# Rescheduling the second query projection and the output transpose around the shared PSUM bank in the latent-attention loop

A Trainium2 kernel in raw Bass, reviewed for correctness before it was run.

## The reference

~~~python
import numpy as np
import jax
import jax.numpy as jnp
def _softmax(x, axis=-1):
    return jax.nn.softmax(x, axis=axis)
def _gelu(x):
    return jax.nn.gelu(x, approximate=True)
def _silu(x):
    return jax.nn.silu(x)
def _sigmoid(x):
    return jax.nn.sigmoid(x)
def _layernorm(x, axis=-1, eps=1e-05):
    m = jnp.mean(x, axis=axis, keepdims=True)
    v = jnp.var(x, axis=axis, keepdims=True)
    return (x - m) / jnp.sqrt(v + eps)
def _scatter_add(tgt, idx, src, axis=0):
    return tgt.at[idx].add(src)
def _segment_sum(src, seg, n):
    return jax.ops.segment_sum(src, seg, n)
kernel_name = 'mk_seq_postln_d2_jaxref_r8_54e96c'
def setup_inputs(seed: int=0):
    np.random.seed(seed)
    _w = jnp.asarray
    def _L0_attn_setup():
        import jax, jax.numpy as jnp
        import numpy as np
        D_MODEL, N_HEADS, LATENT, ROPE = (512, 128, 64, 64)
        HEAD_DIM = D_MODEL // N_HEADS
        B, S = (2, 128)
        key = jax.random.key(seed)
        ks = jax.random.split(key, 9)
        def w(k, i, o):
            return jax.random.normal(k, (i, o), dtype=jnp.float32) * (1.0 / np.sqrt(i))
        return {'x': jax.random.normal(ks[0], (B, S, D_MODEL), dtype=jnp.float32), 'Wq_down': w(ks[1], D_MODEL, LATENT), 'Wq_up': w(ks[2], LATENT, N_HEADS * HEAD_DIM), 'Wq_rope': w(ks[3], D_MODEL, N_HEADS * ROPE), 'Wkv_down': w(ks[4], D_MODEL, LATENT), 'Wk_up': w(ks[5], LATENT, N_HEADS * HEAD_DIM), 'Wv_up': w(ks[6], LATENT, N_HEADS * HEAD_DIM), 'Wk_rope': w(ks[7], D_MODEL, ROPE), 'Wo': w(ks[8], N_HEADS * HEAD_DIM, D_MODEL)}
    _L0_attn_in = _L0_attn_setup()
    def _L0_ffn_setup():
        import jax, jax.numpy as jnp
        import numpy as np
        DIM = 512
        HID = 1376
        R = 16
        SCALING = 32.0 / 16.0
        def _lora_linear(x, w, a, b):
            base = jnp.einsum('bsd,od->bso', x, w)
            low = jnp.einsum('bsr,or->bso', jnp.einsum('bsd,rd->bsr', x, a), b)
            return base + low * SCALING
        key = jax.random.key(seed)
        ks = jax.random.split(key, 10)
        s_in = 1.0 / np.sqrt(DIM)
        s_hid = 1.0 / np.sqrt(HID)
        return {'x': jax.random.normal(ks[0], (4, 256, DIM), jnp.float32), 'w1': jax.random.normal(ks[1], (HID, DIM), jnp.float32) * s_in, 'w3': jax.random.normal(ks[2], (HID, DIM), jnp.float32) * s_in, 'w2': jax.random.normal(ks[3], (DIM, HID), jnp.float32) * s_hid, 'lora_A1': jax.random.normal(ks[4], (R, DIM), jnp.float32) * s_in, 'lora_B1': jax.random.normal(ks[5], (HID, R), jnp.float32) * 0.02, 'lora_A3': jax.random.normal(ks[6], (R, DIM), jnp.float32) * s_in, 'lora_B3': jax.random.normal(ks[7], (HID, R), jnp.float32) * 0.02, 'lora_A2': jax.random.normal(ks[8], (R, HID), jnp.float32) * s_hid, 'lora_B2': jax.random.normal(ks[9], (DIM, R), jnp.float32) * 0.02}
    _L0_ffn_in = _L0_ffn_setup()
    def _L1_attn_setup():
        import jax, jax.numpy as jnp
        import numpy as np
        NUM_HEADS = 32
        NUM_KV_HEADS = 8
        HEAD_DIM = 128
        ROPE_THETA = 10000.0
        def _rope_cos_sin(seq_len, head_dim, dtype):
            inv_freq = 1.0 / ROPE_THETA ** (jnp.arange(0, head_dim, 2, dtype=jnp.float32) / head_dim)
            t = jnp.arange(seq_len, dtype=jnp.float32)
            freqs = jnp.outer(t, inv_freq)
            emb = jnp.concatenate([freqs, freqs], axis=-1)
            return (jnp.cos(emb).astype(dtype), jnp.sin(emb).astype(dtype))
        def _rotate_half(x):
            h = x.shape[-1] // 2
            return jnp.concatenate([-x[..., h:], x[..., :h]], axis=-1)
        def _apply_rope(x, cos, sin):
            return x * cos[None, None] + _rotate_half(x) * sin[None, None]
        key = jax.random.key(seed)
        ks = jax.random.split(key, 5)
        B, S, H = (1, 256, 512)
        return {'hidden_states': jax.random.normal(ks[0], (B, S, H), dtype=jnp.float32), 'Wq': jax.random.normal(ks[1], (H, NUM_HEADS * HEAD_DIM), dtype=jnp.float32) * 0.02, 'Wk': jax.random.normal(ks[2], (H, NUM_KV_HEADS * HEAD_DIM), dtype=jnp.float32) * 0.02, 'Wv': jax.random.normal(ks[3], (H, NUM_KV_HEADS * HEAD_DIM), dtype=jnp.float32) * 0.02, 'Wo': jax.random.normal(ks[4], (NUM_HEADS * HEAD_DIM, H), dtype=jnp.float32) * 0.02}
    _L1_attn_in = _L1_attn_setup()
    def _L1_ffn_setup():
        import jax, jax.numpy as jnp
        import numpy as np
        IN_F = 512
        OUT_F = 512
        N_CLUSTERS = 64
        THRESHOLD = 0.01
        TEMPERATURE = 0.1
        BATCH, SEQ = (4, 256)
        key = jax.random.key(seed)
        k1, k2, k3, k4, k5 = jax.random.split(key, 5)
        s = 1.0 / np.sqrt(IN_F)
        return {'input': jax.random.normal(k1, (BATCH, SEQ, IN_F), dtype=jnp.float32), 'weight': jax.random.normal(k2, (OUT_F, IN_F), dtype=jnp.float32) * s, 'bias': jax.random.uniform(k3, (OUT_F,), dtype=jnp.float32, minval=-s, maxval=s), 'centroids': jax.random.normal(k4, (N_CLUSTERS, IN_F), dtype=jnp.float32) * s, 'assignments': jax.random.randint(k5, (OUT_F,), 0, N_CLUSTERS, dtype=jnp.int32)}
    _L1_ffn_in = _L1_ffn_setup()
    _d = {'L0_attn_x': _L0_attn_in['x'], 'L0_attn_Wq_down': _L0_attn_in['Wq_down'], 'L0_attn_Wq_up': _L0_attn_in['Wq_up'], 'L0_attn_Wq_rope': _L0_attn_in['Wq_rope'], 'L0_attn_Wkv_down': _L0_attn_in['Wkv_down'], 'L0_attn_Wk_up': _L0_attn_in['Wk_up'], 'L0_attn_Wv_up': _L0_attn_in['Wv_up'], 'L0_attn_Wk_rope': _L0_attn_in['Wk_rope'], 'L0_attn_Wo': _L0_attn_in['Wo'], 'L0_ffn_w1': _L0_ffn_in['w1'], 'L0_ffn_w3': _L0_ffn_in['w3'], 'L0_ffn_w2': _L0_ffn_in['w2'], 'L0_ffn_lora_A1': _L0_ffn_in['lora_A1'], 'L0_ffn_lora_B1': _L0_ffn_in['lora_B1'], 'L0_ffn_lora_A3': _L0_ffn_in['lora_A3'], 'L0_ffn_lora_B3': _L0_ffn_in['lora_B3'], 'L0_ffn_lora_A2': _L0_ffn_in['lora_A2'], 'L0_ffn_lora_B2': _L0_ffn_in['lora_B2'], 'L1_attn_Wq': _L1_attn_in['Wq'], 'L1_attn_Wk': _L1_attn_in['Wk'], 'L1_attn_Wv': _L1_attn_in['Wv'], 'L1_attn_Wo': _L1_attn_in['Wo'], 'L1_ffn_weight': _L1_ffn_in['weight'], 'L1_ffn_bias': _L1_ffn_in['bias'], 'L1_ffn_centroids': _L1_ffn_in['centroids'], 'L1_ffn_assignments': _L1_ffn_in['assignments']}
    _x0 = _d['L0_attn_x']
    _d['L0_attn_x'] = jax.random.normal(jax.random.fold_in(jax.random.key(seed), 1), (2, 512, 512), dtype=_x0.dtype)
    del _x0
    return _d
def reference(L0_attn_x, L0_attn_Wq_down, L0_attn_Wq_up, L0_attn_Wq_rope, L0_attn_Wkv_down, L0_attn_Wk_up, L0_attn_Wv_up, L0_attn_Wk_rope, L0_attn_Wo, L0_ffn_w1, L0_ffn_w3, L0_ffn_w2, L0_ffn_lora_A1, L0_ffn_lora_B1, L0_ffn_lora_A3, L0_ffn_lora_B3, L0_ffn_lora_A2, L0_ffn_lora_B2, L1_attn_Wq, L1_attn_Wk, L1_attn_Wv, L1_attn_Wo, L1_ffn_weight, L1_ffn_bias, L1_ffn_centroids, L1_ffn_assignments):
    def _L0_attn_ref(x, Wq_down, Wq_up, Wq_rope, Wkv_down, Wk_up, Wv_up, Wk_rope, Wo):
        import jax, jax.numpy as jnp
        import numpy as np
        D_MODEL, N_HEADS, LATENT, ROPE = (512, 128, 64, 64)
        HEAD_DIM = D_MODEL // N_HEADS
        B, S = (2, 128)
        b, s, _ = x.shape
        c_q = x @ Wq_down
        c_kv = x @ Wkv_down
        q_c = (c_q @ Wq_up).reshape(b, s, N_HEADS, HEAD_DIM)
        q_r = (x @ Wq_rope).reshape(b, s, N_HEADS, ROPE)
        k_c = (c_kv @ Wk_up).reshape(b, s, N_HEADS, HEAD_DIM)
        v_c = (c_kv @ Wv_up).reshape(b, s, N_HEADS, HEAD_DIM)
        k_r = x @ Wk_rope
        scale = jnp.asarray((HEAD_DIM + ROPE) ** 0.5, x.dtype)
        scores = (jnp.einsum('bqhd,bkhd->bhqk', q_c, k_c) + jnp.einsum('bqhd,bkd->bhqk', q_r, k_r)) / scale
        attn = jax.nn.softmax(scores, axis=-1)
        out = jnp.einsum('bhqk,bkhd->bqhd', attn, v_c)
        out = out.reshape(b, s, N_HEADS * HEAD_DIM)
        return out @ Wo
    def _L0_ffn_ref(x, w1, w3, w2, lora_A1, lora_B1, lora_A3, lora_B3, lora_A2, lora_B2):
        import jax, jax.numpy as jnp
        import numpy as np
        DIM = 512
        HID = 1376
        R = 16
        SCALING = 32.0 / 16.0
        def _lora_linear(x, w, a, b):
            base = jnp.einsum('bsd,od->bso', x, w)
            low = jnp.einsum('bsr,or->bso', jnp.einsum('bsd,rd->bsr', x, a), b)
            return base + low * SCALING
        h1 = _lora_linear(x, w1, lora_A1, lora_B1)
        h3 = _lora_linear(x, w3, lora_A3, lora_B3)
        g = jax.nn.silu(h1) * h3
        return _lora_linear(g, w2, lora_A2, lora_B2)
    def _L1_attn_ref(hidden_states, Wq, Wk, Wv, Wo):
        import jax, jax.numpy as jnp
        import numpy as np
        NUM_HEADS = 32
        NUM_KV_HEADS = 8
        HEAD_DIM = 128
        ROPE_THETA = 10000.0
        def _rope_cos_sin(seq_len, head_dim, dtype):
            inv_freq = 1.0 / ROPE_THETA ** (jnp.arange(0, head_dim, 2, dtype=jnp.float32) / head_dim)
            t = jnp.arange(seq_len, dtype=jnp.float32)
            freqs = jnp.outer(t, inv_freq)
            emb = jnp.concatenate([freqs, freqs], axis=-1)
            return (jnp.cos(emb).astype(dtype), jnp.sin(emb).astype(dtype))
        def _rotate_half(x):
            h = x.shape[-1] // 2
            return jnp.concatenate([-x[..., h:], x[..., :h]], axis=-1)
        def _apply_rope(x, cos, sin):
            return x * cos[None, None] + _rotate_half(x) * sin[None, None]
        B, S, H = hidden_states.shape
        nh, nkv, hd = (NUM_HEADS, NUM_KV_HEADS, HEAD_DIM)
        groups = nh // nkv
        q = (hidden_states @ Wq).reshape(B, S, nh, hd).transpose(0, 2, 1, 3)
        k = (hidden_states @ Wk).reshape(B, S, nkv, hd).transpose(0, 2, 1, 3)
        v = (hidden_states @ Wv).reshape(B, S, nkv, hd).transpose(0, 2, 1, 3)
        cos, sin = _rope_cos_sin(S, hd, q.dtype)
        q = _apply_rope(q, cos, sin)
        k = _apply_rope(k, cos, sin)
        k = jnp.repeat(k, groups, axis=1)
        v = jnp.repeat(v, groups, axis=1)
        scale = 1.0 / jnp.sqrt(jnp.asarray(hd, dtype=q.dtype))
        logits = jnp.einsum('bhqd,bhkd->bhqk', q, k) * scale
        causal = jnp.tril(jnp.ones((S, S), dtype=bool))
        neg = jnp.asarray(jnp.finfo(logits.dtype).min, dtype=logits.dtype)
        logits = jnp.where(causal[None, None], logits, neg)
        attn = jax.nn.softmax(logits.astype(jnp.float32), axis=-1).astype(q.dtype)
        out = jnp.einsum('bhqk,bhkd->bhqd', attn, v)
        out = out.transpose(0, 2, 1, 3).reshape(B, S, nh * hd)
        return out @ Wo
    def _L1_ffn_ref(input, weight, bias, centroids, assignments):
        import jax, jax.numpy as jnp
        import numpy as np
        IN_F = 512
        OUT_F = 512
        N_CLUSTERS = 64
        THRESHOLD = 0.01
        TEMPERATURE = 0.1
        BATCH, SEQ = (4, 256)
        shape = input.shape
        x = input.reshape(-1, shape[-1])
        dots = jax.nn.softmax(x @ centroids.T / TEMPERATURE, axis=-1)
        hits = dots > THRESHOLD
        query_sel = jnp.any(hits, axis=1)
        cluster_sel = jnp.any(hits, axis=0)
        row_sel = cluster_sel[assignments]
        dense = x @ weight.T + bias
        out = jnp.where(query_sel[:, None] & row_sel[None, :], dense, jnp.zeros((), dense.dtype))
        return out.reshape(*shape[:-1], -1)
    x = L0_attn_x
    x = _layernorm(x + _L0_attn_ref(x, L0_attn_Wq_down, L0_attn_Wq_up, L0_attn_Wq_rope, L0_attn_Wkv_down, L0_attn_Wk_up, L0_attn_Wv_up, L0_attn_Wk_rope, L0_attn_Wo), axis=-1)
    x = _layernorm(x + _L0_ffn_ref(x, L0_ffn_w1, L0_ffn_w3, L0_ffn_w2, L0_ffn_lora_A1, L0_ffn_lora_B1, L0_ffn_lora_A3, L0_ffn_lora_B3, L0_ffn_lora_A2, L0_ffn_lora_B2), axis=-1)
    x = _layernorm(x + _L1_attn_ref(x, L1_attn_Wq, L1_attn_Wk, L1_attn_Wv, L1_attn_Wo), axis=-1)
    x = _layernorm(x + _L1_ffn_ref(x, L1_ffn_weight, L1_ffn_bias, L1_ffn_centroids, L1_ffn_assignments), axis=-1)
    return x
_drawn_inputs = setup_inputs
def setup_inputs(seed=0):
    import zlib
    import numpy as np
    out = dict(_drawn_inputs(seed))
    spreads = {}
    factors = {'L1_attn_Wq': 4.867, 'L1_attn_Wk': 4.824, 'L1_ffn_bias': 3.352}
    for name, (base, spread) in spreads.items():
        noise = np.random.default_rng([zlib.crc32(name.encode()), seed]).standard_normal(out[name].shape)
        drawn = base * np.exp(spread * noise) if base else spread * noise
        out[name] = jnp.asarray(drawn.astype(out[name].dtype))
    for name, factor in factors.items():
        out[name] = (out[name] * factor).astype(out[name].dtype)
    return out
~~~

## The kernel before

This version passed the check below.

Parts that the change does not touch are left out, as marked.

~~~python
from contextlib import ExitStack
import concourse.bass as bass
from concourse import mybir
F32 = mybir.dt.float32
F32R = mybir.dt.float32r
ACT = mybir.ActivationFunctionType
ALU = mybir.AluOpType
AXX = mybir.AxisListType.X
P = 128
T = 1024
NB = 2
S = T // NB
D = 512
DC = D // P
TT = T // P
ST = S // P
NH0 = 128
HD0 = D // NH0
LAT = 64
ROPE = 64
GH = 4
NG = NH0 // GH
CROWS = 3 * HD0
MROW = 96
KC0 = ROPE + CROWS
def latent_stage(nc, ctx, dram, sb):
    own = ExitStack()
    with own:
        def buf(name, shape, dt=F32):
            return own.enter_context(nc.sbuf_tensor(name, shape, dt))
# ... lines 31 to 41 left out
        bank = [own.enter_context(nc.psum_tensor(f"latent_ps{i}", [P, S], F32)) for i in range(8)]
        def sem(name):
            return ctx.enter_context(nc.semaphore(name))
# ... lines 45 to 59 left out
        def _(sp):
# ... lines 61 to 65 left out
            for i, k in enumerate("qk"):
                planes = (hi[k], hi[k], lo[k]) if k == "q" else (hi[k], lo[k], hi[k])
                for m in range(DC):
                    n = 4 + (i * DC + m) * NB + NB
# ... lines 70 to 90 left out
        def _(act):
            for n, (kind, m, b) in enumerate(jobs):
                act.wait_ge(ps_full, n + 1)
                src = bank[n % 8][:, :]
                if kind == "c":
                    out = cT[:, b * S:(b + 1) * S]
                elif kind == "r":
                    out = sb["K1"][:, b, :]
                elif kind == "v":
                    out = sb["V"][:, m, :]
                else:
                    out = hi[kind][:, m, b * S:(b + 1) * S]
                act.activation(out, src, ACT.Copy).then_inc(act_done, 1)
# ... lines 104 to 109 left out
        def _(dve):
# ... lines 111 to 125 left out
            for n, (kind, m, b) in enumerate(jobs):
# ... lines 127 to 130 left out
                if kind == "c":
                    continue
                if kind == "r":
                    dve.wait_ge(rope_set, GH * (b + 1))
                    for j in range(GH):
                        ins = dve.tensor_tensor(sb["K2"][0:ROPE, b, j, :], src[0:ROPE, :], sb["K1"][0:ROPE, b, :],
                                                ALU.subtract)
                    ins.then_inc(dve_done, 3 if b == 0 else 1)
                else:
                    dve.tensor_tensor(lo[kind][:, m, b * S:(b + 1) * S], src[:, :], hi[kind][:, m, b * S:(b + 1) * S],
                                      ALU.subtract).then_inc(dve_done, 1)
            dve.wait_ge(dve_done, 4 + 4 * DC)
            dve.wait_ge(zeros_set, (2 + GH) * NB)
        @block.tensor
        def _(pe):
            pe.wait_ge(w_in, 64)
            pe.wait_ge(x_in, 16)
            for n, (kind, m, b) in enumerate(jobs):
                if n >= 8:
                    pe.wait_ge(act_done, n - 7)
                    if n - 8 >= 2 and jobs[n - 8][0] != "v":
                        pe.wait_ge(dve_done, n - 7)
                out = bank[n % 8][:, :]
                if kind in "cr":
                    w = w_down if kind == "c" else w_krope
                    for c in range(DC):
                        last = pe.matmul(out, w[:, c, :], xT[:, c, b * S:(b + 1) * S], start=c == 0, stop=c == DC - 1)
                else:
                    if n == 4:
                        pe.wait_ge(act_done, 2)
                    if kind == "q":
                        last = pe.matmul(out, w_up[0:LAT, m * P:(m + 1) * P], cT[0:LAT, b * S:(b + 1) * S],
                                         start=True, stop=True)
                    elif kind == "k":
                        last = pe.matmul(out, w_up[LAT:P, m * P:(m + 1) * P], cT[LAT:P, b * S:(b + 1) * S],
                                         start=True, stop=True)
                    else:
                        last = pe.matmul(out, cT[LAT:P, m * P:(m + 1) * P], w_up[LAT:P, D:2 * D],
                                         start=True, stop=True)
                last.then_inc(ps_full, 1)
def mla_stage(nc, ctx, dram, sb, groups=NG):
    SCALE = float((HD0 + ROPE) ** -0.5)
    own = ExitStack()
    with own:
        def buf(name, shape, dt=F32):
            return own.enter_context(nc.sbuf_tensor(name, shape, dt))
        def sem(name):
            return ctx.enter_context(nc.semaphore(name))
        w_raw = buf("w_raw", [P, DC, 2, P])
        w_hi = buf("w_hi", [P, DC, 2, P], F32R)
        w_lo = buf("w_lo", [P, DC, 2, P], F32R)
        Q1 = sb["Q1"]
        Q2 = sb["Q2"]
        K1 = sb["K1"]
        K2 = sb["K2"]
        KX = sb["KX"]
        probs = buf("probs", [P, GH, ST, S])
        row_max = buf("row_max", [P, ST, GH])
        mrow = sb["mrow"]
        oT = buf("oT", [P, S])
        recip = buf("recip", [P, ST, GH, 1])
        V_slot, V, O, ident = sb["V_slot"], sb["V"], sb["X"], sb["ident"]
        ps_score = [own.enter_context(nc.psum_tensor(f"ps_score{i}", [P, 2, S], F32)) for i in range(2)]
        ps_max = [own.enter_context(nc.psum_tensor(f"ps_max{i}", [P, S], F32)) for i in range(2)]
        ps_x = own.enter_context(nc.psum_tensor("ps_x", [P, S], F32))
        ps_o = own.enter_context(nc.psum_tensor("ps_o", [P, S], F32))
        w_in = sem("wq_in")
        w_step = sem("wq_step")
        w_split = sem("wq_split")
        q_made = sem("q_made")
        q_high = sem("q_high")
        q_low = sem("q_low")
        q_copied = sem("q_copied")
        content_in = [sem(f"content_in{b}") for b in range(NB)]
        max_made = sem("max_made")
        max_taken = sem("max_taken")
        max_turned = sem("max_turned")
        row_made = sem("row_made")
        row_in = sem("row_in")
        scored = sem("scored")
        exped = sem("exped")
        v_in = sem("v_in")
        pv_made = sem("pv_made")
        o_taken = sem("o_taken")
        o_turned = sem("o_turned")
        r_made = sem("r_made")
        o_made = sem("o_made")
        gate_sp, gate_pool = sem("gate_sp"), sem("gate_pool")
        ORDER = [(step[0], int(step[1]), int(step[2])) for step in (
            "v00 v10 m00 v20 m01 v30 m02 s00 m03 s01 m10 o00 s10 m11 q00 m12 q10 m13 q20 "
            "s11 m20 s20 m21 m22 s21 m23 m30 s30 m31 m32 s31 m33").split()]
        w_view = dram["w_qrope"].rearrange("(c p) n -> p c n", p=P)
        block = own.enter_context(nc.Block())
        def run(engine, body):
            body(0, True, groups == 1)
            if groups > 2:
                with engine.Fori(1, groups - 1) as g:
                    body(g, False, False)
            if groups > 1:
                body(groups - 1, False, True)
        @block.sync
        def _(sp):
            def load_w(g):
                sp.dma_start(w_raw[:, :, :, :].rearrange("p c a n -> p c (a n)"),
                             w_view[:, :, bass.ds(g * 2 * P, 2 * P)]).then_inc(w_in, 16)
            def content(g, b):
                for tile, src in ((Q2, "content_q"), (K2, "content_k"), (KX, "content_k")):
                    rows = dram[src][bass.ds(g * GH, GH), :, b * S:(b + 1) * S].rearrange("h r t -> r h t")
                    sp.dma_start(tile[ROPE:KC0, b, :, :].bitcast(F32), rows).then_inc(content_in[b], 16)
            def copy_q(n, b):
                sp.wait_ge(q_high, 2 * n + 2)
                sp.dma_start(Q1[0:ROPE, b, :, :].bitcast(F32), Q2[0:ROPE, b, :, :].bitcast(F32)).then_inc(q_copied, 16)
            load_w(0)
            content(0, 0)
            content(0, 1)
            copy_q(0, 0)
            def body(g, first, last):
                for b in range(NB):
                    n = 2 * g + b
                    sp.wait_ge(row_made, n + 1)
                    sp.dma_start(Q2[MROW:MROW + 1, b, :, :].bitcast(F32), mrow[0:GH, :].bitcast(F32)).then_inc(row_in, 16)
                    if b == 0 and not last:
                        sp.wait_ge(w_split, 2 * g + 2)
                        sp.sem_inc(gate_sp, 1)
                        load_w(g + 1)
                    if not (last and b == 1):
                        copy_q(n + 1, 1 - b)
                    if not last:
                        sp.wait_ge(scored, 8 * (n + 1))
                        sp.sem_inc(gate_sp, 1)
                        content(g + 1, b)
            run(sp, body)
        @block.gpsimd
        def _(pool):
            def split_w(g, pair, first):
                if pair == 0:
                    pool.wait_ge(w_in, 16 * (g + 1))
                if not first:
                    pool.wait_ge(q_made, 4 * g - 1 + pair)
                    pool.sem_inc(gate_pool, 1)
                pool.tensor_copy(w_hi[:, :, pair, :], w_raw[:, :, pair, :]).then_inc(w_step, 1)
                pool.wait_ge(w_step, 2 * g + pair + 1)
                pool.tensor_tensor(w_lo[:, :, pair, :], w_raw[:, :, pair, :], w_hi[:, :, pair, :],
                                   ALU.subtract).then_inc(w_split, 1)
            def values(g, b, n, first):
                if not first:
                    pool.wait_ge(pv_made, n - 1)
                    pool.sem_inc(gate_pool, 1)
                pool.tensor_copy(V_slot[:, b, :, :, 0:HD0],
                                 V[:, b * ST:(b + 1) * ST, bass.ds(g * GH * HD0, GH * HD0)].rearrange(
                                     "p t (h d) -> p t h d", h=GH)).then_inc(v_in, 1)
            split_w(0, 0, True)
            split_w(0, 1, True)
            def body(g, first, last):
                values(g, 0, 2 * g, first)
                if not last:
                    split_w(g + 1, 0, False)
                values(g, 1, 2 * g + 1, first)
                if not last:
                    split_w(g + 1, 1, False)
            run(pool, body)
        @block.scalar
        def _(act):
            def high(n, b, pair):
                act.wait_ge(q_made, 2 * n + pair + 1)
                for k in range(2):
                    ins = act.activation(Q2[0:ROPE, b, 2 * pair + k, :], ps_x[k * ROPE:(k + 1) * ROPE, :], ACT.Copy)
                ins.then_inc(q_high, 1)
            def exp(n, j, half):
                act.wait_ge(scored, 8 * n + 2 * j + half + 1)
                act.activation(probs[:, j, 2 * half:2 * half + 2, :], ps_score[half][:, :, :], ACT.Exp,
                               scale=SCALE).then_inc(exped, 1)
            def take_o(n):
                act.wait_ge(pv_made, n + 1)
                act.activation(oT[:, :], ps_o[:, :], ACT.Copy).then_inc(o_taken, 1)
            for pair in range(2):
                high(0, 0, pair)
            def body(g, first, last):
                for b in range(NB):
                    n = 2 * g + b
                    more = not (last and b == 1)
                    if more:
                        high(n + 1, 1 - b, 0)
                    act.wait_ge(max_turned, n + 1)
                    if not (first and b == 0):
                        act.wait_ge(row_in, 16 * n)
                    act.activation(mrow[0:GH, :], ps_max[0][0:GH, :], ACT.Copy, scale=-1.0).then_inc(row_made, 1)
                    if not (first and b == 0):
                        take_o(n - 1)
                    for kind, j, k in ORDER:
                        if kind == "s":
                            exp(n, j, k)
                        if kind == "q" and j == 2 and more:
                            high(n + 1, 1 - b, 1)
            run(act, body)
            take_o(2 * groups - 1)
        @block.vector
        def _(dve):
            def low(n, b, pair):
                dve.wait_ge(q_high, 2 * n + pair + 1)
                for k in range(2):
                    ins = dve.tensor_tensor(Q1[ROPE:P, b, 2 * pair + k, :], ps_x[k * ROPE:(k + 1) * ROPE, :],
                                            Q2[0:ROPE, b, 2 * pair + k, :], ALU.subtract)
                ins.then_inc(q_low, 1)
            def take_max(n, j, t):
                dve.wait_ge(max_made, 16 * n + 4 * j + t + 1)
                dve.tensor_reduce(row_max[:, t, j:j + 1], ps_max[t % 2][:, :], axis=AXX, op=ALU.max)\
                   .then_inc(max_taken, 1)
            def normalise(g, b, n):
                dve.wait_ge(o_turned, n + 1)
                outs = ps_x[:, :].rearrange("p (t h m) -> p t h m", t=ST, h=GH)
                dve.reciprocal(recip[:, :, :, :], outs[:, :, :, HD0:HD0 + 1]).then_inc(r_made, 1)
                dve.wait_ge(r_made, n + 1)
                for t in range(ST):
                    ins = dve.tensor_tensor(O[:, b * ST + t, bass.ds(g * GH * HD0, GH * HD0)].rearrange(
                        "p (h d) -> p h d", h=GH), outs[:, t, :, 0:HD0],
                        recip[:, t, :, :].broadcast_to([P, GH, HD0]), ALU.mult)
                ins.then_inc(o_made, 1)
            for pair in range(2):
                low(0, 0, pair)
                for j in range(2 * pair, 2 * pair + 2):
                    for t in range(ST):
                        take_max(0, j, t)
            def body(g, first, last):
                for b in range(NB):
                    n = 2 * g + b
                    more = not (last and b == 1)
                    if more:
                        low(n + 1, 1 - b, 0)
                    for kind, j, t in ORDER:
                        if kind == "m" and more:
                            take_max(n + 1, j, t)
                            if (j, t) == (1, 3):
                                low(n + 1, 1 - b, 1)
                        if kind == "o" and not (first and b == 0):
                            normalise(g - 1 + b, 1 - b, n - 1)
            run(dve, body)
            normalise(groups - 1, 1, 2 * groups - 1)
            dve.wait_ge(o_made, 2 * groups)
        @block.tensor
        def _(pe):
            def queries(g, b, n, pair, third):
                if b == 0 and third == 0:
                    pe.wait_ge(w_split, 2 * g + pair + 1)
                w, x = ((w_hi, "xh"), (w_lo, "xh"), (w_hi, "xl"))[third]
                for c in range(DC):
                    last = pe.matmul(ps_x[:, :], w[:, c, pair, :], sb[x][:, c, b * S:(b + 1) * S],
                                     start=third == c == 0, stop=third == 2 and c == DC - 1)
                if third == 2:
                    last.then_inc(q_made, 1)
            def max_scores(g, b, n, j, t, wait_free=True):
                if j % 2 == 0 and t == 0:
                    pe.wait_ge(q_high, 2 * n + j // 2 + 1)
                if j == 0 and t == 0:
                    pe.wait_ge(content_in[b], 48 * (g + 1))
                    if wait_free:
                        pe.wait_ge(row_made, n)
                if wait_free:
                    pe.wait_ge(max_taken, 16 * n + 4 * j + t - 1)
                pe.matmul(ps_max[t % 2][:, :], Q2[0:KC0, b, j, t * P:(t + 1) * P], KX[0:KC0, b, j, :],
                          start=True, stop=True).then_inc(max_made, 1)
            def scores(n, b, j, half, wait_free=True):
                if j == half == 0:
                    pe.wait_ge(q_low, 2 * n + 2)
                    pe.wait_ge(q_copied, 16 * (n + 1))
                    pe.wait_ge(row_in, 16 * (n + 1))
                if wait_free:
                    pe.wait_ge(exped, 8 * n + 2 * j + half - 1)
                for k in range(2):
                    t = 2 * half + k
                    pe.matmul(ps_score[half][:, k, :], K1[:, b, t * P:(t + 1) * P], Q1[:, b, j, :],
                              start=True, stop=False)
                    last = pe.matmul(ps_score[half][:, k, :], K2[0:MROW + 1, b, j, t * P:(t + 1) * P],
                                     Q2[0:MROW + 1, b, j, :], start=False, stop=True)
                last.then_inc(scored, 1)
            def outputs(n, b, t):
                if t == 0:
                    pe.wait_ge(exped, 8 * (n + 1))
                    pe.wait_ge(v_in, n + 1)
                for j in range(GH):
                    last = pe.matmul(ps_o[32 * j:32 * (j + 1), :], V_slot[:, b, t, j, :], probs[:, j, t, :],
                                     start=t == 0, stop=t == ST - 1)
                if t == ST - 1:
                    last.then_inc(pv_made, 1)
            def turn_o(n):
                pe.wait_ge(o_taken, n + 1)
                for t in range(ST):
                    last = pe.transpose(ps_x[:, t * P:(t + 1) * P], oT[:, t * P:(t + 1) * P], ident[:, :])
                last.then_inc(o_turned, 1)
            for pair in range(2):
                if pair:
                    pe.wait_ge(q_low, 1)
                for third in range(3):
                    queries(0, 0, 0, pair, third)
            for j in range(GH):
                for t in range(ST):
                    max_scores(0, 0, 0, j, t, wait_free=4 * j + t >= 2)
            def body(g, first, last):
                for b in range(NB):
                    n = 2 * g + b
                    more = not (last and b == 1)
                    before = not (first and b == 0)
                    if more:
                        pe.wait_ge(q_low, 2 * n + 2)
                        for third in range(3):
                            queries(g + b, 1 - b, n + 1, 0, third)
                    pe.wait_ge(max_taken, 16 * (n + 1))
                    for t in range(ST):
                        ins = pe.transpose(ps_max[0][0:GH, t * P:(t + 1) * P], row_max[:, t, :], ident[:, :])
                    ins.then_inc(max_turned, 1)
                    for kind, j, k in ORDER:
                        if kind == "v" and before:
                            outputs(n - 1, 1 - b, j)
                        if kind == "s":
                            scores(n, b, j, k, wait_free=before or j > 0)
                        if kind == "m" and more:
                            max_scores(g + b, 1 - b, n + 1, j, k)
                        if kind == "o" and before:
                            if more:
                                pe.wait_ge(q_low, 2 * n + 3)
                            turn_o(n - 1)
                        if kind == "q" and more:
                            if j == 0 and before:
                                pe.wait_ge(o_made, n)
                            elif j == 0:
                                pe.wait_ge(q_low, 2 * n + 3)
                            queries(g + b, 1 - b, n + 1, 1, j)
            run(pe, body)
            for t in range(ST):
                outputs(2 * groups - 1, 1, t)
            pe.wait_ge(o_made, 2 * groups - 1)
            turn_o(2 * groups - 1)
EPS = 1e-5
HID = 1376
HT = 11
HP = HT * P
RANK = 16
LORA_SCALE = 2.0
NKV = 8
GQ = 4
NCL = 64
THRESHOLD = 0.01
TEMPERATURE = 0.1
def merge_heads_stage(nc, ctx, dram, sb):
    own = ExitStack()
    with own:
        def sem(name):
            return ctx.enter_context(nc.semaphore(name))
        X, ident = sb["X"], sb["ident"]
        x = own.enter_context(nc.sbuf_tensor("x_sb", [P, TT, D], F32))
        wo = own.enter_context(nc.sbuf_tensor("wo0_sb", [P, DC, D], F32))
        oT = own.enter_context(nc.sbuf_tensor("oT0", [P, 2, DC, P], F32))
        turned = [own.enter_context(nc.psum_tensor(f"turned{i}", [P, DC, P], F32)) for i in range(2)]
        made = [own.enter_context(nc.psum_tensor(f"made{i}", [P, D], F32)) for i in range(2)]
        loaded = sem("wo0_in")
        o_turned = sem("o0_turned")
        o_taken = sem("o0_taken")
        y_made = sem("y0_made")
        y_taken = sem("y0_taken")
        block = own.enter_context(nc.Block())
        @block.sync
        def _(sp):
            sp.dma_start(wo[:, :, :], dram["wo0"].rearrange("(c p) n -> p c n", p=P)).then_inc(loaded, 16)
            sp.dma_start(x[:, :, :], dram["x"].rearrange("(t p) n -> p t n", p=P)).then_inc(loaded, 16)
        @block.tensor
        def _(pe):
            def turn(t):
                if t >= 2:
                    pe.wait_ge(o_taken, t - 1)
                for c in range(DC):
                    last = pe.transpose(turned[t % 2][:, c, :], X[:, t, c * P:(c + 1) * P], ident[:, :])
                last.then_inc(o_turned, 1)
            turn(0)
            pe.wait_ge(loaded, 32)
            for t in range(TT):
                if t + 1 < TT:
                    turn(t + 1)
                pe.wait_ge(o_taken, t + 1)
                if t >= 2:
                    pe.wait_ge(y_taken, t - 1)
                for c in range(DC):
                    last = pe.matmul(made[t % 2][:, :], oT[:, t % 2, c, :], wo[:, c, :], start=c == 0, stop=c == DC - 1)
                last.then_inc(y_made, 1)
        @block.scalar
        def _(act):
            for t in range(TT):
                act.wait_ge(o_turned, t + 1)
                if t >= 2:
                    act.wait_ge(y_made, t - 1)
                act.activation(oT[:, t % 2, :, :], turned[t % 2][:, :, :], ACT.Copy).then_inc(o_taken, 1)
        @block.vector
        def _(dve):
            dve.wait_ge(loaded, 32)
            for t in range(TT):
                dve.wait_ge(y_made, t + 1)
                dve.tensor_tensor(X[:, t, :], made[t % 2][:, :], x[:, t, :], ALU.add).then_inc(y_taken, 1)
            dve.wait_ge(y_taken, TT)
def norm_stage(nc, ctx, name, sb, out=None):
    own = ExitStack()
    with own:
        def sem(s):
            return ctx.enter_context(nc.semaphore(name + s))
        X, ident = sb["X"], sb["ident"]
        stats = own.enter_context(nc.sbuf_tensor(name + "stats", [P, TT, 6], F32))
        moments = own.enter_context(nc.sbuf_tensor(name + "moments", [P, TT, 2], F32))
        dev = own.enter_context(nc.sbuf_tensor(name + "dev", [P, TT], F32))
        eps = own.enter_context(nc.sbuf_tensor(name + "eps", [P, 1], F32))
        turned = [own.enter_context(nc.psum_tensor(f"{name}turned{i}", [P, DC, P], F32)) for i in range(4)]
        eps_set = sem("eps_set")
        counted = sem("counted")
        mean_var = sem("mean_var")
        rooted = sem("rooted")
        inverse = sem("inverse")
        normed = sem("normed")
        x_turned = sem("x_turned")
        high = sem("high")
        low = sem("low")
        stored = sem("stored")
        block = own.enter_context(nc.Block())
        @block.vector
        def _(dve):
# ... lines 552 to 563 left out
            if out is None:
                for t in range(TT):
                    dve.wait_ge(high, t + 1)
                    dve.tensor_tensor(sb["xl"][:, :, t * P:(t + 1) * P], turned[t % 4][:, :, :],
                                      sb["xh"][:, :, t * P:(t + 1) * P], ALU.subtract).then_inc(low, 1)
                dve.wait_ge(low, TT)
        @block.scalar
        def _(act):
# ... lines 572 to 580 left out
        def _(pe):
            if out is None:
                for t in range(TT):
                    pe.wait_ge(normed, t + 1)
                    if t >= 4:
                        pe.wait_ge(low, t - 3)
                    for c in range(DC):
                        last = pe.transpose(turned[t % 4][:, c, :], X[:, t, c * P:(c + 1) * P], ident[:, :])
                    last.then_inc(x_turned, 1)
        @block.sync
        def _(sp):
            if out is not None:
                rows = out.rearrange("(t p) n -> p t n", p=P)
                for t in range(TT):
# ... lines 595 to 597 left out
def swiglu_stage(nc, ctx, dram, sb):
    own = ExitStack()
    with own:
        def buf(name, shape, dt=F32):
            return own.enter_context(nc.sbuf_tensor(name, shape, dt))
        def sem(name):
            return ctx.enter_context(nc.semaphore("ffn_" + name))
# ... lines 605 to 615 left out
        banks = [own.enter_context(nc.psum_tensor(f"ffn_ps{i}", [P, S], F32)) for i in range(8)]
# ... lines 617 to 628 left out
        CUTS = [(0, 512), (512, 512), (1024, HP - 1024)]
        NC = len(CUTS)
        ONE = 1
# ... lines 632 to 646 left out
        def _(act):
# ... lines 648 to 650 left out
            with act.Fori(0, NB) as half:
                for m in range(HT):
                    act.wait_ge(hidden, half * HT + m + 1)
                    if m >= 2:
                        act.wait_ge(g_made, ONE + half * HT + m - 1)
                    else:
                        act.wait_ge(g_made, ONE + half * HT)
                    act.activation(gate[:, m % 2, :], banks[4 + m % 2][:, :], ACT.Silu).then_inc(gated, 1)
        @block.vector
        def _(dve):
# ... lines 661 to 678 left out
            with dve.Fori(0, NB) as half:
                for m in range(HT):
                    dve.wait_ge(gated, half * HT + m + 1)
                    if m >= 2:
                        dve.wait_ge(down, ONE + half * HT + m - 1)
                    else:
                        dve.wait_ge(down, ONE + half * HT)
                    dve.tensor_tensor(g[:, m % 2, :], banks[6 + m % 2][:, :], gate[:, m % 2, :], ALU.mult)\
# ... lines 687 to 693 left out
        def _(pe):
# ... lines 695 to 711 left out
            def project(half, m):
                if m >= 2:
                    pe.wait_ge(g_made, ONE + half * HT + m - 1)
                else:
                    pe.wait_ge(g_made, ONE + half * HT)
                for i in range(2):
# ... lines 718 to 735 left out
def gqa_stage(nc, ctx, dram, sb):
    own = ExitStack()
    with own:
        def buf(name, shape, dt=F32):
            return own.enter_context(nc.sbuf_tensor(name, shape, dt))
        def psum(name, shape):
            return own.enter_context(nc.psum_tensor(name, shape, F32))
        def sem(name):
            return ctx.enter_context(nc.semaphore("gqa_" + name))
        X, xh, xl, ident = sb["X"], sb["xh"], sb["xl"], sb["ident"]
        NU = GQ * NB
# ... lines 747 to 752 left out
        K = [buf(f"k_{k}", [P, NB, S], F32R) for k in ("hi", "lo")]
        Q = [buf(f"q_{k}", [P, 2, S], F32R) for k in ("hi", "lo")]
        V = buf("v1", [P, NB, ST, P])
# ... lines 756 to 760 left out
        O = [buf(f"o_{k}", [P, NB, GQ, S], F32R) for k in ("hi", "lo")]
# ... lines 762 to 799 left out
        START, PER, TAKEN = 4, 3 * NU - 4, 3 * NU - 6
        def ring_query(u): return u
        def ring_next(k): return NU + k
        def ring_out(last, j): return (NU if last else NU + 4) + j
        def take_query(u): return u - 2
        def take_next(k): return NU - 2 + k
        def take_out(last, j): return (NU - 2 if last else NU + 2) + j
        ONE = 1
        RP = NU + 2
# ... lines 809 to 814 left out
        def _(sp):
# ... lines 816 to 826 left out
            def body(kv, last):
                if not last:
                    sp.wait_ge(wkv_split, 2 * (kv + 1))
                    sp.sem_inc(gate_sp, 1)
# ... lines 831 to 838 left out
        def _(pool):
# ... lines 840 to 846 left out
            pool.tensor_copy(mask[:, :, :], mask_raw[:, :, :]).then_inc(mask_set, 1)
            def split(parts, raw, count, at_step):
                pool.sem_inc(gate_pool, 1)
                hi, lo = parts
# ... lines 851 to 853 left out
            EACH = 2 + 2 * GQ
            def split_kv(i, at_step):
                split([w[:, i, :, :] for w in wkv], wkv_raw[:, i, :, :], wkv_split, at_step)
            def split_q(h, at_step):
                split([w[:, h, :, :] for w in wq], wq_raw[:, h, :, :], wq_split, at_step)
            def split_o(h, at_step):
                split([w[:, h, :] for w in wo], wo_raw[:, h, :], wo_split, at_step)
            def rope(n, at, parts):
                pool.wait_ge(summed, n + 1)
# ... lines 863 to 879 left out
            def body(kv, last):
# ... lines 881 to 884 left out
                for u in range(2, NU):
                    pool.wait_ge(scored, NU * kv + u - 1)
                    rope_query(r + u - 2, u, u % 2)
                    if u == 2:
                        pool.wait_ge(wo_in, 16 * (kv + 1))
                        pool.sem_inc(gate_pool, 1)
                        pool.wait_ge(made, START + PER * kv)
                    if u == 3 and not last:
                        pool.wait_ge(wqkv_in, 32 * (kv + 2))
                    kind, h = after[u]
                    if kind == "o" or not last:
                        n += 1
                        {"o": split_o, "kv": split_kv, "q": split_q}[kind](h, s + n)
                if not last:
                    for b in range(NB):
                        pool.wait_ge(scored, NU * kv + NU - 1 + b)
# ... lines 901 to 908 left out
        def _(act):
# ... lines 910 to 916 left out
            def softmax(i, u):
                for k, t in enumerate((3, 2, 0, 1)):
                    act.wait_ge(maxed, ST * i + (3 if k == 1 else k + 1))
                    bank, at = place[t]
                    n = (t + 1) * P
                    act.activation(probs[:, u % 2, t, 0:n], ps_s[bank][:, at:at + n], ACT.Exp,
                                   bias=minus_max[:, t:t + 1], accum_out=sums[:, u % 2, t:t + 1]).then_inc(exped, 1)
            def take_turned(kv, u, k):
                act.wait_ge(turned, 3 * (NU * kv + u) + k + 1)
                n = S if k < 2 else 2 * P
                act.activation(probsT[:, k, 0:n], ps_t[(u + k) % 2][:, 0:n], ACT.Copy).then_inc(t_taken, 1)
            def take_outputs(kv, u):
# ... lines 929 to 950 left out
        def _(dve):
            def rope(n, ring, bank, keys, take, at, first=False, second=False):
                dve.wait_ge(made, ring + 1)
                if not first:
                    dve.wait_ge(summed, n)
                if not first and not second:
                    dve.wait_ge(r_low, n - 1)
                cos, sin = tables[:, 2 * keys, :], 2 * keys + 1
# ... lines 959 to 989 left out
            def body(kv, last):
# ... lines 991 to 1001 left out
                for u in range(1, NU):
                    maxima(i + u, u)
                    normalise(i + u, u)
                    if u < NU - 2:
                        rope(r + u, ring + ring_query(u + 2), (START + ring_query(u + 2)) % 2, 0, tk + u, u % 2)
                        low_o(i + u - 1, u - 1)
                    else:
                        for k in range(2) if not last else ():
                            at = 2 * (u % 2) + k
                            rope(r + NU - 2 + at, ring + ring_next(at), (START + ring_next(at)) % 2, 1 - k, tk + take_next(at), k)
# ... lines 1012 to 1020 left out
        def _(pe):
            TERMS = ((0, 0), (1, 0), (0, 1))
# ... lines 1023 to 1088 left out
            def body(kv, last):
# ... lines 1090 to 1092 left out
                def query(u):
                    pe.wait_ge(wq_split, GQ * kv + u // 2 + 1)
                    if u < 4:
                        pe.wait_ge(v_taken, 2 * kv + u - 1)
                    else:
                        pe.wait_ge(taken, tk + take_query(u) - 1)
                    project(wq, u // 2, u % 2, (START + ring_query(u)) % 2)
# ... lines 1100 to 1107 left out
                for u in range(1, NU):
# ... lines 1109 to 1113 left out
                    if u < NU - 2:
                        query(u + 2)
                    elif not last:
                        b = u % 2
                        pe.wait_ge(wkv_split, 2 * kv + 3)
# ... lines 1119 to 1138 left out
def cluster_stage(nc, ctx, dram, sb):
    own = ExitStack()
    with own:
        def buf(name, shape, dt=F32):
            return own.enter_context(nc.sbuf_tensor(name, shape, dt))
        def sem(name):
            return ctx.enter_context(nc.semaphore("cl_" + name))
# ... lines 1146 to 1166 left out
        ps_l = own.enter_context(nc.psum_tensor("ps_l", [P, TT, NCL], F32))
        ps_c = own.enter_context(nc.psum_tensor("ps_c", [P, D], F32))
        ps_h = own.enter_context(nc.psum_tensor("ps_h", [P, D], F32))
        ps_d = [own.enter_context(nc.psum_tensor(f"ps_d{i}", [P, D], F32)) for i in range(4)]
# ... lines 1171 to 1245 left out
        def _(pe):
            TERMS = ((0, 0), (1, 0), (0, 1))
# ... lines 1248 to 1282 left out
def program(nc, dram, out):
    for name in ("content_q", "content_k"):
        dram[name] = nc.dram_tensor(name, (NH0, CROWS, T), F32, kind="Internal").ap()
    with ExitStack() as ctx:
        def keep(stack, name, shape, dt=F32):
            sb[name] = stack.enter_context(nc.sbuf_tensor(name, shape, dt))
# ... lines 1289 to 1351 left out
def kernel(**inputs):
# ... lines 1353 to 1357 left out
    dram = {n[3:]: nc.dram_tensor(n, a.shape, mybir.dt.from_np(a.dtype), kind="ExternalInput").ap()
            for n, a in arrays.items()}
    out = nc.dram_tensor("out", (T, D), F32, kind="ExternalOutput").ap()
# ... lines 1361 to 1364 left out
~~~

## The change

The change reorders the software-pipelined step list of `mla_stage`. The second query pair of the next half-group is now projected early in a trip, before this trip's scores, and the output transpose takes `ps_x` after it. A new `l00` step places the vector engine's low-part subtraction explicitly, and the tensor engine's waits on `q_low` and `o_made` are re-derived for the new sequence of owners of `ps_x`. The aim is to have the next queries ready sooner and to keep the tensor engine from waiting for normalisation in the middle of a trip.

~~~diff
--- before.py
+++ after.py
@@ -216,10 +216,10 @@
         r_made = sem("r_made")
         o_made = sem("o_made")
         gate_sp, gate_pool = sem("gate_sp"), sem("gate_pool")
         ORDER = [(step[0], int(step[1]), int(step[2])) for step in (
-            "v00 v10 m00 v20 m01 v30 m02 s00 m03 s01 m10 o00 s10 m11 q00 m12 q10 m13 q20 "
-            "s11 m20 s20 m21 m22 s21 m23 m30 s30 m31 m32 s31 m33").split()]
+            "v00 v10 m00 v20 m01 v30 m02 q00 m03 q10 m10 q20 m11 s00 l00 m12 s01 m13 o00 s10 m20 s11 m21 m22 "
+            "s20 m23 m30 s21 m31 s30 m32 s31 m33").split()]
         w_view = dram["w_qrope"].rearrange("(c p) n -> p c n", p=P)
         block = own.enter_context(nc.Block())
         def run(engine, body):
             body(0, True, groups == 1)
@@ -359,10 +359,10 @@
                         low(n + 1, 1 - b, 0)
                     for kind, j, t in ORDER:
                         if kind == "m" and more:
                             take_max(n + 1, j, t)
-                            if (j, t) == (1, 3):
-                                low(n + 1, 1 - b, 1)
+                        if kind == "l" and more:
+                            low(n + 1, 1 - b, 1)
                         if kind == "o" and not (first and b == 0):
                             normalise(g - 1 + b, 1 - b, n - 1)
             run(dve, body)
             normalise(groups - 1, 1, 2 * groups - 1)
@@ -430,9 +430,12 @@
                     n = 2 * g + b
                     more = not (last and b == 1)
                     before = not (first and b == 0)
                     if more:
-                        pe.wait_ge(q_low, 2 * n + 2)
+                        if first:
+                            pe.wait_ge(q_low, 2 * n + 2)
+                        if not first:
+                            pe.wait_ge(o_made, n - 1)
                         for third in range(3):
                             queries(g + b, 1 - b, n + 1, 0, third)
                     pe.wait_ge(max_taken, 16 * (n + 1))
                     for t in range(ST):
@@ -446,14 +449,14 @@
                         if kind == "m" and more:
                             max_scores(g + b, 1 - b, n + 1, j, k)
                         if kind == "o" and before:
                             if more:
-                                pe.wait_ge(q_low, 2 * n + 3)
+                                pe.wait_ge(q_low, 2 * n + 4)
+                            else:
+                                pe.wait_ge(o_made, n - 1)
                             turn_o(n - 1)
                         if kind == "q" and more:
-                            if j == 0 and before:
-                                pe.wait_ge(o_made, n)
-                            elif j == 0:
+                            if j == 0:
                                 pe.wait_ge(q_low, 2 * n + 3)
                             queries(g + b, 1 - b, n + 1, 1, j)
             run(pe, body)
             for t in range(ST):
~~~

## The check

The check is the build for the chip, then a run in the instruction-level simulator with its race detector on. The run must end, and the outputs must be finite and agree with the reference within bounds. The ways it can end:

A. it passes
B. a data race: two accesses to the same memory (SBUF, PSUM or DRAM) that nothing orders, a PSUM bank conflict among them
C. a semaphore race: a wait that different increments can meet, or an increment or clear that is not ordered with a wait and can change what the wait sees
D. deadlock or hang: instructions wait on each other for ever, whether the build finds the cycle, the simulator stops, or the run times out
E. NaN or inf turns up in an output or on the way
F. wrong values: finite, but they differ from the reference by more than the check allows
G. a read of memory that was never written or still holds another tile's data, or an access out of bounds
H. the build refuses the kernel: no space, an operand or instruction that the hardware rules do not allow, or a check of the builder such as low-precision accumulation
I. the chip stops the program with an error

## The review, before the run

**ps_x, the buffer the change is about.** The owners in trip n are now pair 0 of n+1, pair 1 of n+1, then `turn_o(n-1)`.
- `low(m, pair)` brings `q_low` to 2m+pair+1, and `normalise(m)` brings `o_made` to m+1.
- Pair 1 waits `q_low` 2n+3, so low of pair 0 is done. Safe.
- `turn_o(n-1)` waits `q_low` 2n+4, so low of pair 1 is done. Safe.
- Trip start, later groups: `o_made` n-1 means `normalise(n-2)`, the last reader in trip n-1, is done. Safe.
- Group 0: trip 0 waits `q_low` 2 and trip 1 waits 4. Trip 0 has no `o` step, so these cover the last reader.
- Last trip: no queries run, and the `else` branch waits `o_made` n-1. The closing `turn_o` waits `2 * groups - 1`. Safe.

**Step list.** It holds 4 `v`, 16 `m` in order, 8 `s` in order, `q00 q10 q20`, one `o` and one `l`. Only the vector engine acts on `l`.

**Deadlock.**
- DVE runs m00 to m11, then low of pair 1. That needs `q_high` 2n+4, hence PE's q20, which comes before m11 on PE.
- PE's m12 needs only m10 taken. `o00` needs `l00`, and m22 needs m20, which DVE takes after normalise. No cycle.
- ACT reaches `high(n+1, 1-b, 1)` after `row_made` and `take_o`, whose producers all precede q20 on PE.
- The pool's `q_made` 4g-1+pair and `pv_made` waits still look backwards only.

**Other buffers.**
- `probs`: s00 still follows v30.
- `ps_o` and `oT`: `turn_o` still waits `o_taken`, and the next `pv_made` follows it on PE.
- `ps_score`: the `exped` wait is unchanged.
- `row_max` and `ps_max`: unchanged.
- Q1 and Q2 of half 1-b: their last readers are trip n-1's scores, before `q_made` of trip n.

**DMA semaphores.**
- `row_in`: the next row DMA follows `row_made`, before which ACT waits `row_in` 16n. Safe.
- `w_in`: the next load follows `w_split`, after the pool waited on `w_in`. Safe.
- `content_in`: one semaphore per half, and the next load follows `scored`. Safe.
- `q_copied`: one semaphore for both halves. Its only waiter is `pe.wait_ge(q_copied, 16 * (n + 1))` at s00 of trip n. SP issues `copy_q(n + 1, 1 - b)` once `q_high` reaches 2n+4, which follows q20 of trip n.

In the old list q20 came after s00, so copy n+1 could be issued only after PE had seen copy n complete. In the new list, `q00 m03 q10 m10 q20 m11 s00`, q20 comes first.

Trip 0 with numbers: `copy_q(0, 0)` is issued in the prologue. PE finishes q20 without touching `q_copied`, ACT raises `q_high` to 4, and SP may issue `copy_q(1, 1)`. PE then waits for 16, and the increments of either copy, or a mixture, can supply it.

Nothing else closes the gap. SP's waits on `row_made`, `w_split` and `scored` of trip n-1 prove at most copy n-1. Sharing the SP queue is no proof: the Trainium skill's "DMA: Bandwidth & Descriptors" page says completion is not FIFO per issuing engine, and that two in-flight DMAs on one semaphore can satisfy a wait meant for the first. The same holds for every later n. In practice copy n has most of a trip to land, so values would probably be right, but an order-based detector does not use that slack. A `q_copied` per half, like `content_in`, or an SP wait on `q_copied` before the next copy, would restore the order.

**Numerics, shapes, space.** No operand, dtype or allocation changes.

**Least trust:** `q_copied` between `copy_q` and s00. The main doubt is whether the detector treats DMAs of one queue as ordered.

Chances: A 21, B 7, C 65, D 3, E 0.5, F 2, G 0.5, H 0.5, I 0.5.

Forecast: C

## The result

The version failed with a semaphore race.

~~~text
SemaphoreRace: SP (I-376) increments semaphore 116:q_copied from 16 to 32 and is not ordered after PE (I-1307)'s wait for it >= 16, which can be met by SP (I-369) (incremented it to 16) and also by this update: on hardware the wait may pass after either.
~~~

## The repair

A later version passed the same check. Against the failing version:

~~~diff
--- before.py
+++ after.py
@@ -194,19 +194,19 @@
         ps_max = [own.enter_context(nc.psum_tensor(f"ps_max{i}", [P, S], F32)) for i in range(2)]
         ps_x = own.enter_context(nc.psum_tensor("ps_x", [P, S], F32))
         ps_o = own.enter_context(nc.psum_tensor("ps_o", [P, S], F32))
         w_in = sem("wq_in")
         w_step = sem("wq_step")
         w_split = sem("wq_split")
         q_made = sem("q_made")
         q_high = sem("q_high")
         q_low = sem("q_low")
-        q_copied = sem("q_copied")
+        q_copied = [sem(f"q_copied{b}") for b in range(NB)]
         content_in = [sem(f"content_in{b}") for b in range(NB)]
         max_made = sem("max_made")
         max_taken = sem("max_taken")
         max_turned = sem("max_turned")
         row_made = sem("row_made")
         row_in = sem("row_in")
         scored = sem("scored")
         exped = sem("exped")
         v_in = sem("v_in")
@@ -233,19 +233,19 @@
             def load_w(g):
                 sp.dma_start(w_raw[:, :, :, :].rearrange("p c a n -> p c (a n)"),
                              w_view[:, :, bass.ds(g * 2 * P, 2 * P)]).then_inc(w_in, 16)
             def content(g, b):
                 for tile, src in ((Q2, "content_q"), (K2, "content_k"), (KX, "content_k")):
                     rows = dram[src][bass.ds(g * GH, GH), :, b * S:(b + 1) * S].rearrange("h r t -> r h t")
                     sp.dma_start(tile[ROPE:KC0, b, :, :].bitcast(F32), rows).then_inc(content_in[b], 16)
             def copy_q(n, b):
                 sp.wait_ge(q_high, 2 * n + 2)
-                sp.dma_start(Q1[0:ROPE, b, :, :].bitcast(F32), Q2[0:ROPE, b, :, :].bitcast(F32)).then_inc(q_copied, 16)
+                sp.dma_start(Q1[0:ROPE, b, :, :].bitcast(F32), Q2[0:ROPE, b, :, :].bitcast(F32)).then_inc(q_copied[b], 16)
             load_w(0)
             content(0, 0)
             content(0, 1)
             copy_q(0, 0)
             def body(g, first, last):
                 for b in range(NB):
                     n = 2 * g + b
                     sp.wait_ge(row_made, n + 1)
                     sp.dma_start(Q2[MROW:MROW + 1, b, :, :].bitcast(F32), mrow[0:GH, :].bitcast(F32)).then_inc(row_in, 16)
@@ -383,22 +383,22 @@
                     pe.wait_ge(q_high, 2 * n + j // 2 + 1)
                 if j == 0 and t == 0:
                     pe.wait_ge(content_in[b], 48 * (g + 1))
                     if wait_free:
                         pe.wait_ge(row_made, n)
                 if wait_free:
                     pe.wait_ge(max_taken, 16 * n + 4 * j + t - 1)
                 pe.matmul(ps_max[t % 2][:, :], Q2[0:KC0, b, j, t * P:(t + 1) * P], KX[0:KC0, b, j, :],
                           start=True, stop=True).then_inc(max_made, 1)
-            def scores(n, b, j, half, wait_free=True):
+            def scores(g, n, b, j, half, wait_free=True):
                 if j == half == 0:
                     pe.wait_ge(q_low, 2 * n + 2)
-                    pe.wait_ge(q_copied, 16 * (n + 1))
+                    pe.wait_ge(q_copied[b], 16 * (g + 1))
                     pe.wait_ge(row_in, 16 * (n + 1))
                 if wait_free:
                     pe.wait_ge(exped, 8 * n + 2 * j + half - 1)
                 for k in range(2):
                     t = 2 * half + k
                     pe.matmul(ps_score[half][:, k, :], K1[:, b, t * P:(t + 1) * P], Q1[:, b, j, :],
                               start=True, stop=False)
                     last = pe.matmul(ps_score[half][:, k, :], K2[0:MROW + 1, b, j, t * P:(t + 1) * P],
                                      Q2[0:MROW + 1, b, j, :], start=False, stop=True)
@@ -439,19 +439,19 @@
                             queries(g + b, 1 - b, n + 1, 0, third)
                     pe.wait_ge(max_taken, 16 * (n + 1))
                     for t in range(ST):
                         ins = pe.transpose(ps_max[0][0:GH, t * P:(t + 1) * P], row_max[:, t, :], ident[:, :])
                     ins.then_inc(max_turned, 1)
                     for kind, j, k in ORDER:
                         if kind == "v" and before:
                             outputs(n - 1, 1 - b, j)
                         if kind == "s":
-                            scores(n, b, j, k, wait_free=before or j > 0)
+                            scores(g, n, b, j, k, wait_free=before or j > 0)
                         if kind == "m" and more:
                             max_scores(g + b, 1 - b, n + 1, j, k)
                         if kind == "o" and before:
                             if more:
                                 pe.wait_ge(q_low, 2 * n + 4)
                             else:
                                 pe.wait_ge(o_made, n - 1)
                             turn_o(n - 1)
                         if kind == "q" and more:
~~~

## Why

**The fault.** `copy_q` counts every half on one semaphore: `.then_inc(q_copied, 16)`. The only waiter is PE, at the first score step of trip n: `pe.wait_ge(q_copied, 16 * (n + 1))`. That wait means "copy n has landed" only if copy n+1 cannot start until PE has passed it or copy n has landed.

The new step list removed that condition.
- SP issues `copy_q(n + 1, 1 - b)` after `sp.wait_ge(q_high, 2 * n + 2)`, called with n+1, so after `q_high` reaches 2n+4.
- ACT raises `q_high` to 2n+4 in `high(n + 1, 1 - b, 1)`, at step `q20`, after `q_made` reaches 2n+4.
- PE raises `q_made` to 2n+4 with the last matmul of `q20`.

In the old list `s00` stood before `q20` on both engines. PE had therefore passed the `q_copied` wait before `q20`. ACT had also run the `exp` steps of `s00`, `s01` and `s10`, which wait on `scored`, before `high`. Both facts ordered copy n+1 after the wait. In the new list, `q00 m03 q10 m10 q20 m11 s00`, `q20` precedes `s00` on both engines, and both facts are gone.

**The message.** The wait value is 16(n+1), so a wait for 16 is trip 0 only.
1. The prologue issues `copy_q(0, 0)`, which takes the count from 0 to 16. This is I-369.
2. In trip 0 PE finishes `q20` without touching `q_copied`, and ACT brings `q_high` to 4.
3. SP has passed `row_made` 1 and `w_split` 2, neither of which depends on PE's `s00`. It issues `copy_q(1, 1)`, which takes the count from 16 to 32. This is I-376.
4. PE's wait for 16 at `s00`, I-1307, has no order against step 3.

SP's `scored` wait stands after `copy_q(n + 1, 1 - b)` in its body, so it comes too late to help. The same arithmetic holds for every later trip that issues a copy; the tool named the first.

**The repair.** `q_copied` becomes a list with one semaphore per half. Copy n increments `q_copied[b]`, and PE waits `pe.wait_ge(q_copied[b], 16 * (g + 1))`. By trip n = 2g+b, half b has had g+1 copies, so the value is right: 16 for trips 0 and 1, 32 for trips 2 and 3.

Copy n+1 now counts on the other semaphore. The next increment of the same one is copy n+2, issued in trip n+1. Two things order it after the wait of trip n:
- SP first waits `sp.wait_ge(scored, 8 * (n + 1))` in trip n. The last group skips that wait, but then copy n+2 does not exist.
- Copy n+2 needs `q20` of trip n+1, which follows `s00` of trip n on PE.

This is a cure: only copy n can now meet the wait for copy n. Passing `g` into `scores` and its call serves the new wait value. No line of the repair is unrelated, and the new step list stays.

**Not settled.** No run shows whether the failing version's values were right, because the check stopped at the semaphore race. An SP wait for copy n on the shared semaphore before issuing copy n+1 would keep the two copies from being in flight together. Whether the check accepts that form is not known, since it was not run.

## On a chip

It could do harm: the DMA page of the Trainium skill says two DMAs in flight on one semaphore can satisfy a wait before the first has fully landed, because each engine adds its own +1. PE would then read rows of `Q1[0:ROPE, b]` that copy n had not yet written, giving wrong scores with no error. How often the copy would be late enough is not shown, since nothing here ran on a chip.

## The review in hindsight

The forecast was right, and it named the place, the trip and the mechanism the tool later reported. The deciding step was asking, for each DMA semaphore, whether a later DMA on it could be in flight at the wait. That led to: "In the old list q20 came after s00, so copy n+1 could be issued only after PE had seen copy n complete. In the new list, `q00 m03 q10 m10 q20 m11 s00`, q20 comes first."

It then closed the escape routes by checking what SP's `row_made`, `w_split` and `scored` waits prove, and it refused to count the shared SP queue as an order. The remaining doubt, whether the detector treats DMAs of one queue as ordered, is answered by the message for these two increments: both come from SP and they were still reported.

Its first proposed remedy, a `q_copied` per half like `content_in`, is the repair that passed. Its derivation of the `ps_x` waits agrees with the pass, since the repair leaves those lines alone. Its second remedy, an SP wait before the next copy, was not run: it would order the two copies. No flaw shows in the rest.

## What to carry to other kernels

When a schedule is reordered, recheck the semaphores of buffers that the change does not mention, because an old step order may have been the only thing keeping two DMAs on one semaphore from being in flight together. For each wait on a counting DMA semaphore, find the first DMA beyond the ones it counts that increments the same semaphore, and name the line that orders its issue after the wait or after the completion of the DMAs it counts. If there is none, giving each buffer half its own semaphore is one repair; recount the wait values per half, and ask the same question again of each new semaphore. Issue from the same queue does not supply that order.
